# A change to a kernel

A Trainium2 kernel in raw Bass. Each change is traced through the code before it is run; then its result is given, and at the end why.

## The inputs

The reference program's inputs, by name, type and shape:

~~~text
L0_attn_x: float32 [1, 2048, 512]
L0_attn_W_qkv: float32 [512, 1536]
L0_attn_b_qkv: float32 [1536]
L0_attn_W_out: float32 [512, 512]
L0_attn_b_out: float32 [512]
L0_ffn_W1: float32 [2048, 512]
L0_ffn_W2: float32 [512, 2048]
L0_ffn_W3: float32 [2048, 512]
L0_c: float32 [1, 512]
L0_wmod: float32 [512, 3072]
L1_attn_Wq: float32 [512, 512]
L1_attn_bq: float32 [512]
L1_attn_Wk: float32 [512, 512]
L1_attn_bk: float32 [512]
L1_attn_Wv: float32 [512, 512]
L1_attn_bv: float32 [512]
L1_attn_Wo: float32 [512, 512]
L1_attn_bo: float32 [512]
L1_ffn_gate_w: float32 [1408, 512]
L1_ffn_up_w: float32 [1408, 512]
L1_ffn_down_w: float32 [512, 1408]
L1_ffn_gate_s: float32 [1408]
L1_ffn_up_s: float32 [1408]
L1_ffn_down_s: float32 [512]
L1_c: float32 [1, 512]
L1_wmod: float32 [512, 3072]
~~~

## The kernel

This version passes the check below. Parts that the changes do not touch are left out, as marked.

~~~python
from contextlib import ExitStack
import concourse.bass as bass
from concourse import mybir
F32 = mybir.dt.float32
F32R = mybir.dt.float32r
BF16 = mybir.dt.bfloat16
ALU = mybir.AluOpType
ACT = mybir.ActivationFunctionType
AX_X = mybir.AxisListType.X
P = 128
S = 2048
D = 512
HEADS = 16
HD = D // HEADS
G = HEADS // 4
KT = D // P
T = S // P
NB = S // 512
TB = 512 // P
H0 = 2048
# ... lines 21 to 25 left out
BIASROW = 3 * HD
def build_program(nc, a, out):
    with ExitStack() as whole:
# ... lines 29 to 44 left out
        banks = whole.enter_context(nc.psum_tensor("banks", [P, 8, 512], F32))
        bank = [banks[:, i, :] for i in range(8)]
# ... lines 47 to 50 left out
        early = sb(whole, "early_weights", [P, KT * D])
# ... lines 52 to 59 left out
        w2_mixed = dram("w2_mixed", [H0, D])
# ... lines 61 to 70 left out
        class Norm:
# ... lines 72 to 89 left out
            def cols(self, b):
                at = 512 * (b % 2 if self.used else b)
                return slice(at, at + 512)
            def half_stats_vector(self, dve, b, half):
                for t in (2 * half, 2 * half + 1):
                    nc.vector.bn_stats(self.stats[:, t, :], self.src(b, t)).then_inc(self.stats_done, 1)
            def stats_vector(self, dve, b, halves=(0, 1)):
# ... lines 97 to 103 left out
                nc.vector.tensor_scalar(self.ve[:, q, :], self.mv[:, q, :, 1], LN_EPS, None,
                                        ALU.add).then_inc(self.stats_done, 1)
# ... lines 106 to 109 left out
            def z_vector(self, dve, b):
# ... lines 111 to 116 left out
                for t in range(TB):
                    nc.vector.tensor_scalar(self.z[:, b % self.zbufs, t, :], self.src(b, t), self.mv[:, q, t, 0:1],
                                            self.rstd[:, q, t:t + 1], ALU.subtract,
                                            ALU.mult).then_inc(self.z_ready, 1)
            def tensor(self, pe, b):
                pe.wait_ge(self.z_ready, TB * (b + 1))
                for k in range(KT):
# ... lines 124 to 126 left out
                    for t in range(TB):
                        last = nc.tensor.transpose(bank[i % 2][:, t * P:(t + 1) * P],
                                                   self.z[:, b % self.zbufs, t, k * P:(k + 1) * P], ident[:])
                    last.then_inc(self.turned, 1)
            def h_scalar(self, act, b):
                def hi(k):
# ... lines 133 to 136 left out
                    nc.scalar.copy(self.ht[0][:, k, self.cols(b)], self.h[:, i % 2, :]).then_inc(self.hi_ready, 1)
                for k in range(KT):
# ... lines 139 to 142 left out
                    nc.scalar.activation(self.h[:, i % 2, :], bank[i % 2][:], ACT.Identity,
# ... lines 144 to 147 left out
            def split_vector(self, dve, b):
                for k in range(KT):
                    i, cols = KT * b + k, self.cols(b)
                    if k % 2:
                        dve.wait_ge(self.h_ready, i + 1)
                        nc.vector.tensor_copy(self.ht[0][:, k, cols], self.h[:, i % 2, :]).then_inc(self.hi_ready, 1)
                    dve.wait_ge(self.hi_ready, i + 1)
                    nc.vector.tensor_tensor(self.ht[1][:, k, cols], self.h[:, i % 2, :],
                                            self.ht[0][:, k, cols], ALU.subtract).then_inc(self.ht_ready, 1)
        HALF = 6
        def product(dst, lhs, rhs, n, first=True, last=True, before=None, behind=None):
            for i in range(n):
# ... lines 160 to 163 left out
                nc.tensor.matmul(dst, lh, rh, start=(first and i == 0), stop=False)
                nc.tensor.matmul(dst, lh, rl, start=False, stop=False)
                mm = nc.tensor.matmul(dst, ll, rh, start=False, stop=(last and i == n - 1))
                if behind and i < n - 1:
                    behind(i)
            return mm
        with ExitStack() as ctx:
# ... lines 171 to 218 left out
            w_ready = sem(ctx, "w_ready")
# ... lines 220 to 224 left out
            PER = 2 * G + TB
# ... lines 226 to 239 left out
            tokens_b = sb(whole, "tokens_b", [P, T * D], side="right")
            ctx0 = tokens_b[:, :].rearrange("p (g t) -> p g t", g=G)
            QS = 4
            KS = 7
            PS = 4
# ... lines 245 to 247 left out
                    qst.append(sb(amem, f"qst{i}", [P, 4, 512], F32R))
                kst.append(sb(amem, f"kst{i}", [P, 4, 512], F32R))
            probs = sb(amem, "probs", [P, PS, 4, 512])
            pairs_own = sb(amem, "pairs_own", [P, 4, 512])
            pairs = [early_square, pairs_own]
# ... lines 253 to 259 stand in the diff
            q_loaded = [sem(ctx, f"q_loaded{i}") for i in range(QS)]
            max_stored = [sem(ctx, f"max_stored{i}") for i in range(QS)]
            ones_ready = sem(ctx, "ones_ready")
            max_mm = sem(ctx, "max_mm")
            max_read = sem(ctx, "max_read")
# ... lines 265 to 270 left out
            probs_read = sem(ctx, "probs_read")
            pair_ready = sem(ctx, "pair_ready")
            pairs_used = sem(ctx, "pairs_used")
            fin_step = sem(ctx, "fin_step")
            ctx_done = sem(ctx, "ctx_done")
            fw_loaded = sem(ctx, "fw_loaded")
            fw_step = sem(ctx, "fw_step")
            fw_stored = sem(ctx, "fw_stored")
# ... lines 279 to 287 stand in the diff
            slots = []
            for n in range(NQ):
                for i in range(tiles_of(n)):
                    if n and i == TURN_AFTER:
                        slots.append((n - 1, tiles_of(n - 1)))
                    slots.append((n, i))
            slots.append((NQ - 1, tiles_of(NQ - 1)))
            slot_at = {slot: at for at, slot in enumerate(slots)}
            turn_at = [slot_at[(n, tiles_of(n))] for n in range(NQ)]
# ... lines 297 to 301 left out
            QUADS = quads_before(NQ)
            def schedule():
                done, per_quad = PRELUDE, []
                goals = [(quads_before(n) - LEAD, turn_at[n] + 1) for n in range(1, NQ)]
                for q in range(QUADS):
                    free = max(n for n in range(NQ) if n < QS or quads_before(n - QS + 1) + AFTER_LOAD <= q)
                    limit = slot_at[(free + 1, 0)] if free + 1 < NQ else len(slots)
# ... lines 309 to 313 left out
            def max_bank(slot):
                return bank[6 + slot % 2 if slot < PRELUDE else slot % 3]
            max_of_quad = schedule()
            max_quads = 1 + max(q for q in range(QUADS) if len(max_of_quad[q]))
            WIDE_FROM = 4 * (max_quads + (-max_quads) % 3)
            def score_bank(sh):
                return bank[(3, 4, 5, 0, 1, 2)[(sh - WIDE_FROM) % 6] if sh >= WIDE_FROM else 3 + sh % 3]
            quad_of_turn = [next((q for q in range(QUADS) if turn_at[n] in max_of_quad[q]), -1) for n in range(NQ)]
            steps = [(n, i) for n in range(NQ) for i in range(2 * (n % NB + 1))]
# ... lines 323 to 331 stand in the diff
                dst = max_bank(slot)
                if i == 0:
                    pe.wait_ge(q_loaded[n % QS], 48 * (n // QS + 1))
                    pe.wait_ge(k_loaded[n % KS], 48 * (n // KS + 1))
                if slot == 0:
                    pe.wait_ge(mod_copied, len(VECTORS))
                    pe.wait_ge(mod_read, len(VECTORS))
                elif slot == PRELUDE:
# ... lines 340 to 343 left out
                elif slot >= PRELUDE + 3:
                    pe.wait_ge(max_read, slot - 2)
                if i == tiles_of(n):
                    pe.wait_ge(max_chain, n + 1)
                    nc.tensor.transpose(dst[0:4 * TB, 0:P], neg_max[:], ident[:]).then_inc(max_mm, 1)
                    return
                ht, c = divmod(i, j + 1)
                h, t = divmod(ht, TB)
                wide = 512 if c < j else max(P * (t + 1), 2 * P)
                mm = nc.tensor.matmul(dst[:, 0:wide], qst[n % QS][0:BIASROW, h, P * t:P * t + P],
                                      kst[(NB * g + c) % KS][0:BIASROW, h, 0:wide],
                                      start=True, stop=(c < j))
                if c == j:
                    at = P * t
                    mw = 2 * P if t == 0 else P
                    mm = nc.tensor.matmul(dst[:, at:at + mw], ident16[:], mask_queries[:, 0:mw],
                                          start=False, stop=True)
                mm.then_inc(max_mm, 1)
            def max_vector(dve, slot):
                n, i = slots[slot]
                g, j = divmod(n, NB)
                dve.wait_ge(max_mm, slot + 1)
                if i == tiles_of(n):
# ... lines 367 to 371 left out
                    nc.vector.tensor_tensor(max_rows[:, 1, :], turned_max, max_rows[:, 0, :].bitcast(F32),
                                            ALU.subtract).then_inc(max_read, 1)
                    dve.wait_ge(max_read, slot + 1)
                    dve.sem_inc(rows_ready, 1)
                    return
                ht, c = divmod(i, j + 1)
# ... lines 378 to 389 left out
            def qkv_sync(sp):
# ... lines 391 to 397 left out
                def load_x(b):
                    rows = slice(TB * b, TB * b + TB)
# ... lines 400 to 411 left out
                load_x(1)
                sp.dma_start(w_raw[1], tile_rows(a["w_qkv"][1])).then_inc(w_loaded[1], 16)
                sp.dma_start(w_raw[2], tile_rows(a["w_qkv"][2])).then_inc(w_loaded[2], 16)
                load_x(2)
                load_x(3)
# ... lines 417 to 422 stand in the diff
                        pool.wait_ge(norm.z_ready, TB * NB)
                        for i in range(2):
                            nc.gpsimd.memset(kst[i][BIASROW:BIASROW + 2, :, :].bitcast(F32), 1.0).then_inc(ones_ready, 1)
                            pool.wait_ge(ones_ready, i + 1)
                    hi, lo = ((q_hi, q_lo), (k_hi, k_lo))[m // G]
# ... lines 428 to 435 stand in the diff
                pool.wait_ge(gates_stored, 16)
                for i in range(2):
                    pool.wait_ge(qk_stored[i], 32 * NB * G)
            def qkv_tensor(pe):
                def modulate(q):
                    i, second = 2 + q // 2, q % 2
                    (sums if second else products)(i)
                def products(i):
# ... lines 444 to 449 left out
                    for k in range(KT):
                        mm = nc.tensor.matmul(bank[6][32 * k:32 * k + 32, :], cwide[:, l, k, :],
                                              wmod[i % 2][:, k, :], start=True, stop=True)
                    mm.then_inc(mod_mm, 1)
                def sums(i):
# ... lines 455 to 460 left out
                    if vec in (GA, GB):
                        mm = nc.tensor.matmul(bank[7][:], picks[:], mod_parts[:, i % 2, :], start=True, stop=True)
                    else:
                        for k in range(KT):
                            mm = nc.tensor.matmul(bank[7][:, k:k + 1], mod_parts[:, i % 2, P * k:P * k + P],
                                                  picks[:, 0:1], start=True, stop=True)
                    mm.then_inc(mod_sum, 1)
                def item(b, m):
                    cols = norm.cols(b)
# ... lines 470 to 474 left out
                    if b == 0 and m % G == 0 and m:
                        pe.wait_ge(w_ready, KT + m // G)
                    def chunk_ready(k):
                        pe.wait_ge(norm.ht_ready, KT * b + k + 1)
                        if b == 0:
                            pe.wait_ge(w_ready, k + 1)
                    if n >= 4:
                        pe.wait_ge(qkv_out, n - 3)
                    dst = bank[2 + n % 4][:]
                    if m < 2 * G:
                        i, c = m // G, slice(P * (m % G), P * (m % G) + P)
                        mm = product(dst, lambda k: (w_hi[:, i, k, c], w_lo[:, i, k, c]),
                                     lambda k: (ht_hi[:, k, cols], ht_lo[:, k, cols]), KT,
                                     before=chunk_ready if m == 0 else None, behind=maxima)
                    else:
                        at = cols.start + P * (m - 2 * G)
                        c = slice(at, at + P)
                        mm = product(dst, lambda k: (ht_hi[:, k, c], ht_lo[:, k, c]),
                                     lambda k: (w_hi[:, 2, k, :], w_lo[:, 2, k, :]), KT, behind=maxima)
                    mm.then_inc(qkv_done, 1)
# ... lines 495 to 501 left out
            def qkv_scalar(act):
# ... lines 503 to 506 left out
                def copy_parts(i):
# ... lines 508 to 510 left out
                    nc.scalar.copy(mod_parts[:, i % 2, :], bank[6][:]).then_inc(mod_copied, 1)
                def item(b, m):
# ... lines 513 to 520 left out
                    nc.scalar.activation(out_hi[:, e % 2, :], bank[2 + (PER * b + m) % 4][:], ACT.Identity,
# ... lines 522 to 543 left out
            def qkv_vector(dve):
# ... lines 545 to 548 left out
                def take_sum(i):
                    l, vec = VECTORS[i]
                    dve.wait_ge(mod_sum, i + 1)
                    if vec not in (GA, GB):
                        nc.vector.tensor_scalar(mod_cols[:, l, vec, :], bank[7][:, 0:KT],
                                                1.0 if vec in (CA, CB) else 0.0, None,
                                                ALU.add).then_inc(mod_read, 1)
# ... lines 556 to 560 left out
                    nc.vector.tensor_scalar(gate_sign, bank[7][:], 0.0, 2.0, ALU.is_ge, ALU.mult).then_inc(gate_step, 1)
                    nc.vector.tensor_scalar(gate_size[:], bank[7][:], -1.0, 0.25, ALU.mult, ALU.max).then_inc(gate_step, 1)
                    dve.wait_ge(gate_step, done + 2)
                    nc.vector.tensor_tensor(gate_size[:], bank[7][:], gate_size[:], ALU.max).then_inc(gate_step, 1)
                    dve.wait_ge(gate_step, done + 3)
                    nc.vector.scalar_tensor_tensor(out=gate_rows[:, l, int(vec == GB), :], in0=gate_sign,
                                                   scalar=-1.0, in1=gate_size[:], op0=ALU.add,
                                                   op1=ALU.mult).then_inc(gate_step, 1)
                    dve.wait_ge(gate_step, done + 4)
                    dve.sem_inc(mod_read, 1)
                def item(b, m):
# ... lines 572 to 574 left out
                    src = bank[2 + n % 4][:]
                    if m < 2 * G:
# ... lines 577 to 582 left out
                        nc.vector.scalar_tensor_tensor(out=out_lo[:, e % 2, :], in0=src,
                                                       scalar=bias_cols[:, m:m + 1], in1=out_hi[:, e % 2, :],
                                                       op0=ALU.add, op1=ALU.subtract).then_inc(qkv_out, 1)
                        dve.wait_ge(qkv_out, n + 1)
                        dve.sem_inc(qk_lo_ready, 1)
                    else:
# ... lines 589 to 591 left out
                        nc.vector.tensor_tensor(v[:, TB * b + m - 2 * G, :], src, bias_v[:],
                                                ALU.add).then_inc(qkv_out, 1)
# ... lines 594 to 596 left out
                def weights(i):
                    if i == 0:
                        for k in range(KT):
                            dve.wait_ge(w_hi_ready, k + 1)
                            nc.vector.tensor_tensor(w_lo[:, 0, k, :], w_raw[0][:, k, :], w_hi[:, 0, k, :],
                                                    ALU.subtract).then_inc(w_ready, 1)
                        return
                    dve.wait_ge(w_hi_ready, KT + i)
                    nc.vector.tensor_tensor(w_lo[:, i, :, :], w_raw[i], w_hi[:, i, :, :],
                                            ALU.subtract).then_inc(w_ready, 1)
# ... lines 607 to 626 left out
            def attend_sync(sp):
                def load(n):
                    g, j = divmod(n, NB)
                    cols = slice(512 * j, 512 * j + 512)
# ... lines 631 to 634 left out
                    elif n == 2:
                        sp.wait_ge(norm.turned, KT * NB)
                    elif n == 3:
# ... lines 638 to 640 left out
                    elif n == NB:
                        for i in range(2):
                            sp.wait_ge(qk_stored[i], 32 * NB * G)
                    for part, (qs, ks) in enumerate(((q_hi, k_hi), (q_hi, k_lo), (q_lo, k_hi))):
                        rows = slice(HD * part, HD * part + HD)
                        sp.dma_start(qst[n % QS][rows, :, :].bitcast(F32),
                                     qs[g, :, cols].rearrange("(h d) t -> d h t", h=4)).then_inc(q_loaded[n % QS], 16)
                        sp.dma_start(kst[n % KS][rows, :, :].bitcast(F32),
                                     ks[g, :, cols].rearrange("(h d) t -> d h t", h=4)).then_inc(k_loaded[n % KS], 16)
# ... lines 650 to 658 left out
                                 ).then_inc(max_stored[n % QS], 16)
                for n in range(3):
                    load(n)
                rows_of_max(0)
                load(3)
                loads = [(quads_before(n - QS + 1), 1, n) for n in range(QS, NQ)]
# ... lines 665 to 700 stand in the diff
                for i in range(2, KS):
# ... lines 702 to 716 stand in the diff
                def score(s, half, h):
                    n, i = steps[s]
                    g, j = divmod(n, NB)
                    kt = 2 * i + half
                    sh = 4 * (2 * s + half) + h
                    if i == half == h == 0:
                        pe.wait_ge(max_stored[n % QS], 16 * (n // QS + 1))
                        pe.wait_ge(ones_ready, n + 1 if n < 2 else KS + 1)
                    t = kt - TB * j
                    c0 = min(first_column(n, kt), 2 * P)
                    dst = score_bank(sh)
                    if WIDE_FROM + 3 <= sh < WIDE_FROM + 6:
                        pe.wait_ge(max_read, len(slots))
                    elif sh >= WIDE_FROM + 6:
                        pe.wait_ge(exp_done, sh - 5)
                    elif sh >= 3:
# ... lines 733 to 735 left out
                    ck, at = NB * g + kt // TB, P * (kt % TB)
                    mm = nc.tensor.matmul(dst[:, c0:512], kst[ck % KS][0:BIASROW + 2, h, at:at + P],
                                          qst[n % QS][0:BIASROW + 2, h, c0:512], start=True, stop=(t < 0))
                    if t >= 0:
                        mw = 2 * P if t == 3 else P
                        mm = nc.tensor.matmul(dst[:, c0:c0 + mw], ident16[:], mask_keys[:, 2 * P - mw:2 * P],
                                              start=False, stop=True)
                    mm.then_inc(score_mm, 1)
                def phase(s, half):
                    tiles = max_of_quad[2 * s + half]
                    for h in range(4):
                        score(s, half, h)
                        for slot in tiles[len(tiles) * h // 4:len(tiles) * (h + 1) // 4]:
# ... lines 749 to 759 stand in the diff
                    g, j = divmod(n, NB)
                    diagonal = not off_diagonal(s)
                    last = i == 2 * j + 1
                    if i == 0 and n:
                        pe.wait_ge(ctx_done, n)
                    elif i == 0:
                        pe.wait_ge(max_read, PRELUDE)
                        pe.wait_ge(ones_ready, 3)
                    for half in range(2):
                        q, kt = 2 * s + half, 2 * i + half
                        c0 = first_column(n, kt)
                        pe.wait_ge(exp_done, 4 * q + 4)
                        for h in range(4):
                            at = HD * (4 * g + h)
                            mm = nc.tensor.matmul(bank[6][HD * h:HD * h + HD, c0:512], v[:, kt, at:at + HD],
                                                  probs[:, q % PS, h, c0:512], start=(kt == 0),
                                                  stop=(last and half == 1))
                        if not diagonal:
# ... lines 778 to 791 stand in the diff
                        sum_pair(s - 2)
                    if s:
                        context(s - 1)
                    phase(s, 1)
                context(len(steps) - 1)
            def attend_scalar(act):
                for s, (n, i) in enumerate(steps):
                    for half in range(2):
                        q = 2 * s + half
                        c0 = P * max(2 * i + half - TB * (n % NB), 0)
                        for h in range(4):
                            sh = 4 * q + h
# ... lines 804 to 811 stand in the diff
                def final_tile(n):
                    return pairs_own[:, 0, :] if n == NQ - 1 else early_gate[:]
                def finalize(n, part):
                    g, j = divmod(n, NB)
                    tile = final_tile(n)
                    if part == 0:
                        dve.wait_ge(probs_read, quads_before(n + 1))
                        nc.vector.transpose(tile, bank[7][:]).then_inc(fin_step, 1)
                    elif part == 1:
                        dve.wait_ge(fin_step, 3 * n + 1)
                        nc.vector.reciprocal(turned_rec[:], tile.rearrange("p (b a) -> p b a", a=32)[:, :, 0]).then_inc(fin_step, 1)
                    elif part == 2:
                        dve.wait_ge(fin_step, 3 * n + 2)
# ... lines 825 to 832 stand in the diff
                    for slot in max_of_quad[2 * s]:
                        max_vector(dve, slot)
                    tiles = max_of_quad[2 * s + 1]
                    for part in range(4):
                        if n and i == 0:
# ... lines 838 to 840 left out
                for part in range(4):
                    finalize(NQ - 1, part)
# ... lines 843 to 865 left out
        def project_out(ctx, tag, there, next_w, bias, src, src_ready, res_ready):
# ... lines 867 to 876 left out
            w_ready = sem(ctx, tag + "w_ready")
# ... lines 878 to 882 left out
            class Parts:
# ... lines 884 to 886 left out
                def next_sync(sp):
                    sp.wait_ge(w_ready, KT)
# ... lines 889 to 894 left out
                def weights_vector(dve):
                    def lo(k):
                        dve.wait_ge(w_hi_s, k + 1)
                        nc.vector.tensor_tensor(w_lo[:, k, :], raw[:, k, :], w_hi[:, k, :], ALU.subtract).then_inc(w_ready, 1)
# ... lines 899 to 906 left out
                def bias_gpsimd(pool):
                    pool.wait_ge(bias_gated, 1)
                    for t in range(T):
                        res_ready(pool, t)
                        nc.gpsimd.tensor_tensor(x[:, t, :], x[:, t, :], bias_row[:], ALU.add).then_inc(xb_ready, 1)
                def half(i):
                    return src[:, :, 2 * P * i:2 * P * i + 2 * P]
                def hi_scalar(act, i):
# ... lines 915 to 917 left out
                    nc.scalar.copy(c_hi[:, i % 2, :, :], Parts.half(i)).then_inc(hi_s, 1)
                def lo_vector(dve, i):
                    dve.wait_ge(hi_s, i + 1)
                    nc.vector.tensor_tensor(c_lo[:, i % 2, :, :], Parts.half(i), c_hi[:, i % 2, :, :],
                                            ALU.subtract).then_inc(c_ready, 1)
                def tensor(pe, i):
                    pe.wait_ge(c_ready, i + 1)
                    for t in range(2):
# ... lines 926 to 928 left out
                        c = slice(P * t, P * t + P)
                        for g in range(G):
                            if n == 0:
                                pe.wait_ge(w_ready, g + 1)
                            mm = product(bank[2 + n % 4][:], lambda _: (c_hi[:, i % 2, g, c], c_lo[:, i % 2, g, c]),
                                         lambda _: (w_hi[:, g, :], w_lo[:, g, :]), 1, first=(g == 0), last=(g == G - 1))
                        mm.then_inc(proj, 1)
                def add_vector(dve, i):
                    for n in (2 * i, 2 * i + 1):
                        dve.wait_ge(proj, n + 1)
                        dve.wait_ge(xb_ready, n + 1)
                        nc.vector.tensor_tensor(x[:, n, :], bank[2 + n % 4][:], x[:, n, :], ALU.add).then_inc(x_ready, 1)
# ... lines 941 to 993 left out
        def feed_forward(tag, layer, there, gate_w, up_w, down_w, hidden, ht, gate_s=None, up_s=None,
# ... lines 995 to 998 left out
            steps = [(s, b) for s in range(len(segs)) for b in range(NB)]
# ... lines 1000 to 1002 left out
            with ExitStack() as ctx:
# ... lines 1004 to 1046 left out
                with nc.Block() as block:
                    @block.sync
                    def _(sp):
# ... lines 1050 to 1071 left out
                        if store is not None:
                            last = len(steps) - NB
                            for b in range(NB):
                                for t in range(TB):
                                    sp.wait_ge(x_added, TB * (last + b) + t + 1)
# ... lines 1077 to 1080 left out
                    def _(pe):
# ... lines 1082 to 1089 left out
                        def up(k):
                            s, b = steps[k]
                            cols = slice(512 * b, 512 * b + 512)
                            for c in range(len(segs[s])):
# ... lines 1094 to 1097 left out
                                for m in range(2):
                                    if s and b == 0 and c == 0:
                                        pe.wait_ge(gu_ready, gu_before(s) + m + 1)
                                    mm = product(bank[2 * (u % 2) + m][:],
# ... lines 1102 to 1104 left out
                                mm.then_inc(up_mm, 1)
# ... lines 1106 to 1177 left out
                    def _(dve):
                        def weights(s):
                            w = len(segs[s]) * P
                            for piece, (m, ks) in enumerate(gu_pieces(s)):
                                dve.wait_ge(gu_hi, gu_before(s) + piece + 1)
                                nc.vector.tensor_tensor(wl[m][:, s % 2, ks, 0:w], raws(s)[m][:, ks, 0:w],
                                                        wh[m][:, s % 2, ks, 0:w], ALU.subtract).then_inc(gu_ready, 1)
                            if mixed:
                                dve.wait_ge(b_hi_s, s + 1)
                                nc.vector.tensor_tensor(dl[:, s % 2, :, :], raw_d, dh[:, s % 2, :, :], ALU.subtract).then_inc(b_ready, 1)
                            else:
                                dve.wait_ge(d_loaded, 16 * (s + 1))
                        def down_weights(s, c):
# ... lines 1191 to 1195 left out
                            src = bank[7][:] if mixed else raw_d[:, c, :]
                            nc.vector.tensor_tensor(down[:, c, :], src, drow, ALU.mult).then_inc(down_s_, 1)
# ... lines 1198 to 1200 left out
                            nc.vector.tensor_tensor(dl[:, s % 2, c, :], down[:, c, :], dh[:, s % 2, c, :],
                                                    ALU.subtract).then_inc(d_ready, 1)
                        def hidden_lo(k, c):
                            u = ubase[k] + c
                            dve.wait_ge(hh_s, u + 1)
                            nc.vector.tensor_tensor(hl[:, k % 2, c, :], act_[:, u % 2, :], hh[:, k % 2, c, :],
                                                    ALU.subtract).then_inc(hl_s, 1)
                        def add_x(k, tiles=range(TB)):
                            s, b = steps[k]
                            for t in tiles:
# ... lines 1211 to 1215 left out
                                nc.vector.tensor_tensor(xt, bank[4 + n % 3][:], xt, ALU.add).then_inc(x_added, 1)
                        weights(0)
                        dve.wait_ge(gate_loaded, 16)
                        if mixed:
                            nc.vector.tensor_scalar(drow, gate, float(H0) ** -0.5, None, ALU.mult).then_inc(drow_ready, 1)
# ... lines 1221 to 1299 left out
        with ExitStack() as ffn:
# ... lines 1301 to 1304 left out
            with ExitStack() as ctx:
# ... lines 1306 to 1324 left out
                w_ready = sem(ctx, "w5_ready")
# ... lines 1326 to 1336 left out
                PER = G + 2 * TB
# ... lines 1338 to 1342 left out
                with nc.Block() as block:
                    @block.sync
                    def _(sp):
# ... lines 1346 to 1353 left out
                        sp.wait_ge(w_ready, KT)
# ... lines 1355 to 1360 left out
                    def _(pool):
                        for k in range(KT):
                            pool.wait_ge(w_hi_ready, k + 1)
                            nc.gpsimd.tensor_tensor(w_lo[:, 0, k, :], w_raw[0][:, k, :], w_hi[:, 0, k, :],
                                                    ALU.subtract).then_inc(w_ready, 1)
                    @block.tensor
                    def _(pe):
                        def kv_step(i):
                            pe.wait_ge(k_ready, i + 1)
                            pe.wait_ge(read5, PER * (i // TB) + G + 2 * (i % TB) + 2)
                            for g in range(G):
                                first = i == 0 and g % 2 == 0
                                mm = nc.tensor.matmul(bank[6 + g // 2][:, (g % 2) * kv_cols:(g % 2 + 1) * kv_cols],
                                                      k_tile[:, i % 2, P * g:P * g + P], v_tile[:, i % 2, g, :],
                                                      start=first, stop=(i == T - 1), skip_group_check=True)
                            mm.then_inc(kv_mm, 1)
                        def item(b, m):
                            cols, n = norm.cols(b), PER * b + m
                            if n >= 4:
                                pe.wait_ge(read5, n - 3)
                            def chunk_ready(k):
                                pe.wait_ge(norm.ht_ready, KT * b + k + 1)
                                if b == 0:
                                    pe.wait_ge(w_ready, k + 1)
                            dst = bank[2 + n % 4][:]
                            if m < G:
                                c = slice(P * m, P * m + P)
                                mm = product(dst, lambda k: (w_hi[:, 0, k, c], w_lo[:, 0, k, c]),
                                             lambda k: (ht_hi[:, k, cols], ht_lo[:, k, cols]), KT,
                                             before=chunk_ready if m == 0 else None)
                            else:
                                i = 1 + (m - G) % 2
                                if b == 0 and m < G + 2:
                                    pe.wait_ge(w_ready, KT + i)
                                at = cols.start + P * ((m - G) // 2)
                                c = slice(at, at + P)
                                mm = product(dst, lambda k: (ht_hi[:, k, c], ht_lo[:, k, c]),
                                             lambda k: (w_hi[:, i, k, :], w_lo[:, i, k, :]), KT)
                            mm.then_inc(proj5, 1)
# ... lines 1400 to 1441 left out
                    def _(dve):
                        def weights(i):
                            dve.wait_ge(w_hi_ready, KT + i)
                            dve.wait_ge(w_ready, KT + i - 1)
                            nc.vector.tensor_tensor(w_lo[:, i, :, :], w_raw[i], w_hi[:, i, :, :],
                                                    ALU.subtract).then_inc(w_ready, 1)
                        def item(b, m):
                            n = PER * b + m
                            if m < G:
# ... lines 1451 to 1453 left out
                                if b == 0 and m == 0:
                                    dve.wait_ge(w_ready, KT + 2)
# ... lines 1456 to 1461 left out
                            if (m - G) % 2 == 0:
                                if i >= 2:
                                    dve.wait_ge(k_ready, i - 1)
                                nc.vector.tensor_tensor(k_biased[:, i % 2, :], bank[2 + n % 4][:], bk[:],
                                                        ALU.add).then_inc(read5, 1)
                            else:
                                if i >= 2:
                                    dve.wait_ge(kv_mm, i - 1)
                                nc.vector.tensor_tensor(v_tile[:, i % 2, :, 0:P],
                                                        bank[2 + n % 4][:].rearrange("p (g e) -> p g e", g=G),
                                                        bv[:].rearrange("p (g e) -> p g e", g=G),
                                                        ALU.add).then_inc(read5, 1)
# ... lines 1474 to 1485 left out
                        for g in range(G):
                            src = bank[6 + g // 2][:, (g % 2) * kv_cols:(g % 2 + 1) * kv_cols]
# ... lines 1488 to 1491 left out
            with ExitStack() as ctx:
# ... lines 1493 to 1496 left out
                at = qt
# ... lines 1498 to 1514 left out
                def zb_step(pe, i):
                    b, g = divmod(i, G)
                    dst = use_bank(pe, ("zb", i))
# ... lines 1518 to 1538 left out
                def in_two_parts(step):
                    def steps(engine, b, part):
# ... lines 1541 to 1545 left out
                with nc.Block() as block:
# ... lines 1547 to 1556 left out
                    def _(pe):
                        for g in range(G):
                            for b in range(NB):
                                last = nc.tensor.matmul(bank[7][32 * b:32 * b + 32, :], k_sum[:, g, :],
# ... lines 1561 to 1668 left out
~~~

## The check

Each version is built for the chip and then run in the instruction-level simulator with its race detector on. The run must end, and the outputs must be finite and agree with the reference within bounds. A version can fail by a data race, a semaphore race, a deadlock, NaN or inf, wrong values, a read of memory that it has not written, or a refusal by the build. The simulator fills memory that was never written with NaN and refuses most reads of bytes that still belong to an earlier tile. The race detector takes semaphore waits and drains, with what follows from them, as order. Queue order serves between TensorE's matmuls and transposes, except in the row-tile case below; on another engine it does not order a compute instruction's write after an earlier compute instruction's read, whatever the distance. It also counts as data races, when nothing orders them, two engines on one PSUM bank and 32-partition quadrant, reads included; two matmuls from different row tiles of one tiling mode into one bank and quadrant; and two Pool instructions in which different Q7 cores both read or both write the same 16 partitions, the cores being counted from each operand's start partition. A wait on an engine's compute instruction covers its earlier compute instructions. Most reads of SBUF or PSUM bytes last written under another tensor's name are refused, padding included.

## Change 1, to the kernel above

~~~diff
--- before.py
+++ after.py
@@ -253,7 +253,7 @@
             ones = sb(amem, "ones", [P, HD])
             turned_rec = sb(amem, "turned_rec", [P, TB * 4])
             FW = 64
-            fw = [tokens_b[:, 6144 + 1024 * i:7168 + 1024 * i].rearrange("p (c d) -> p c d", c=H0 // P)
+            fw = [early[:, FW * (H0 // P) * i:FW * (H0 // P) * (i + 1)].rearrange("p (c d) -> p c d", c=H0 // P)
                   for i in range(2)]
             NQ = G * NB
             k_loaded = [sem(ctx, f"k_loaded{i}") for i in range(KS)]
@@ -279,9 +279,6 @@
             def quads_before(n):
                 g, j = divmod(n, NB)
                 return g * (2 * NB * (NB + 1)) + 2 * j * (j + 1)
-            def off_before(n):
-                g, j = divmod(n, NB)
-                return g * (NB * (NB - 1)) + j * (j - 1)
             def tiles_of(n):
                 return 4 * TB * (n % NB + 1)
             TURN_AFTER = 4
@@ -323,9 +320,13 @@
             def off_diagonal(s):
                 n, i = steps[s]
                 return i < 2 * (n % NB)
-            def off_index(s):
+            pair_index = {}
+            for s, (n, i) in enumerate(steps):
+                if off_diagonal(s) or n % NB or i:
+                    pair_index[s] = len(pair_index)
+            def pair_column(s):
                 n, i = steps[s]
-                return off_before(n) + i
+                return P * max(2 * i + 1 - TB * (n % NB), 0)
             def max_tensor(pe, slot):
                 n, i = slots[slot]
                 g, j = divmod(n, NB)
@@ -417,6 +418,30 @@
                 for i in range(2, len(VECTORS)):
                     load_mod(i)
             def qkv_gpsimd(pool):
+                w2 = a["w2t"].rearrange("(c p) d -> p c d", p=P)
+                w2m = w2_mixed.rearrange("(c p) d -> p c d", p=P)
+                SLICES = D // FW
+                def load_columns(c):
+                    if c == 0:
+                        pool.wait_ge(w_ready, KT + 2)
+                    pool.dma_start(fw[c % 2], w2[:, :, FW * c:FW * c + FW]).then_inc(fw_loaded, 16)
+                def butterfly(c, r, odd):
+                    if r == odd == 0:
+                        pool.wait_ge(fw_loaded, 16 * (c + 1))
+                        if c:
+                            pool.wait_ge(fw_stored, 16 * c)
+                    if odd == 0:
+                        pool.wait_ge(fw_step, 8 * c + 2 * r)
+                    half = 1 << r
+                    src = fw[(c + r) % 2].rearrange("p (a b h) d -> p a b (h d)", b=2, h=half)
+                    dst = fw[(c + r + 1) % 2].rearrange("p (a b h) d -> p a b (h d)", b=2, h=half)
+                    nc.gpsimd.tensor_tensor(dst[:, :, odd, :], src[:, :, 0, :], src[:, :, 1, :],
+                                            ALU.subtract if odd else ALU.add).then_inc(fw_step, 1)
+                def finish_columns(c):
+                    pool.wait_ge(fw_step, 8 * c + 8)
+                    pool.dma_start(w2m[:, :, FW * c:FW * c + FW], fw[c % 2]).then_inc(fw_stored, 16)
+                    if c + 1 < SLICES:
+                        load_columns(c + 1)
                 for e in range(NB * 2 * G):
                     b, m = e // (2 * G), e % (2 * G)
                     if e == 3 * 2 * G:
@@ -428,8 +453,21 @@
                     cols = slice(512 * b, 512 * b + 512)
                     pool.wait_ge(qk_hi_ready, e + 1)
                     pool.dma_start(hi[m % G, :, cols], out_hi[:, e % 2, :].bitcast(F32)).then_inc(qk_stored[e % 2], 16)
+                    c, r = divmod(e - 4, 4)
+                    if c >= 0:
+                        butterfly(c, r, 0)
                     pool.wait_ge(qk_lo_ready, e + 1)
                     pool.dma_start(lo[m % G, :, cols], out_lo[:, e % 2, :].bitcast(F32)).then_inc(qk_stored[e % 2], 16)
+                    if c >= 0:
+                        butterfly(c, r, 1)
+                        if r == 3:
+                            finish_columns(c)
+                    elif r == 3:
+                        load_columns(0)
+                for r in range(4):
+                    butterfly(SLICES - 1, r, 0)
+                    butterfly(SLICES - 1, r, 1)
+                finish_columns(SLICES - 1)
                 pool.wait_ge(gate_step, 4 * 4)
                 pool.dma_start(gates.rearrange("(one r) d -> one r d", one=1),
                                gate_rows[0:1, :, :, :].rearrange("p l g d -> p (l g) d")).then_inc(gates_stored, 16)
@@ -665,36 +703,20 @@
                 turns = [(quad_of_turn[n], 0, n) for n in range(1, NQ)]
                 for _, is_load, n in sorted(loads + turns):
                     (load if is_load else rows_of_max)(n)
-                sp.wait_ge(pairs_used, off_before(NQ))
+                sp.wait_ge(pairs_used, len(pair_index))
                 sp.wait_ge(ctx_done, NQ - 1)
                 load_early_projection(sp, a["w_out0"], 0)
             def attend_gpsimd(pool):
-                w2 = a["w2t"].rearrange("(c p) d -> p c d", p=P)
-                w2m = w2_mixed.rearrange("(c p) d -> p c d", p=P)
-                def load_columns(s):
-                    cols = slice(FW * s, FW * s + FW)
-                    if s:
-                        pool.wait_ge(fw_stored, 16 * s)
-                    pool.dma_start(fw[0], w2[:, :, cols]).then_inc(fw_loaded, 16)
-                def butterflies(s):
-                    cols = slice(FW * s, FW * s + FW)
-                    pool.wait_ge(fw_loaded, 16 * (s + 1))
-                    for r in range(4):
-                        half = 1 << r
-                        src = fw[r % 2].rearrange("p (a b h) d -> p a b (h d)", b=2, h=half)
-                        dst = fw[1 - r % 2].rearrange("p (a b h) d -> p a b (h d)", b=2, h=half)
-                        nc.gpsimd.tensor_tensor(dst[:, :, 0, :], src[:, :, 0, :], src[:, :, 1, :], ALU.add).then_inc(fw_step, 1)
-                        nc.gpsimd.tensor_tensor(dst[:, :, 1, :], src[:, :, 0, :], src[:, :, 1, :], ALU.subtract).then_inc(fw_step, 1)
-                        pool.wait_ge(fw_step, 8 * s + 2 * r + 2)
-                    pool.dma_start(w2m[:, :, cols], fw[0]).then_inc(fw_stored, 16)
                 def add_pair(s):
-                    o = off_index(s)
+                    o, c0 = pair_index[s], pair_column(s)
+                    if o == 0:
+                        pool.wait_ge(fw_stored, 16 * (D // FW))
                     if o >= 2:
                         pool.wait_ge(pairs_used, o - 1)
                     for h in range(4):
                         pool.wait_ge(exp_done, 4 * (2 * s + 1) + h + 1)
-                        nc.gpsimd.tensor_tensor(pairs[o % 2][:, h, :], probs[:, 2 * s % PS, h, :],
-                                                probs[:, (2 * s + 1) % PS, h, :], ALU.add).then_inc(pair_ready, 1)
+                        nc.gpsimd.tensor_tensor(pairs[o % 2][:, h, c0:512], probs[:, 2 * s % PS, h, c0:512],
+                                                probs[:, (2 * s + 1) % PS, h, c0:512], ALU.add).then_inc(pair_ready, 1)
                 pool.wait_ge(qkv_done, PER * NB)
                 pool.wait_ge(qkv_out, PER * NB)
                 nc.gpsimd.memset(ones[:], 1.0).then_inc(ones_ready, 1)
@@ -702,15 +724,8 @@
                     pool.wait_ge(ones_ready, i + 1)
                     nc.gpsimd.memset(kst[i][BIASROW:BIASROW + 2, :, :].bitcast(F32), 1.0).then_inc(ones_ready, 1)
                 pool.wait_ge(ones_ready, KS + 1)
-                mixed_at = {n: s for s, n in enumerate((0, 1, 2, 4, 5, 6, 8, 9))}
-                for s, (n, i) in enumerate(steps):
-                    if i == 0 and n in mixed_at:
-                        load_columns(mixed_at[n])
-                    if off_diagonal(s):
-                        add_pair(s)
-                    elif i == 2 * (n % NB) and n in mixed_at:
-                        butterflies(mixed_at[n])
-                pool.wait_ge(fw_stored, 16 * (D // FW))
+                for s in pair_index:
+                    add_pair(s)
             def attend_tensor(pe):
                 def first_column(n, kt):
                     return P * max(kt - TB * (n % NB), 0)
@@ -749,11 +764,11 @@
                             max_tensor(pe, slot)
                 def sum_pair(s):
                     n, i = steps[s]
-                    o = off_index(s)
+                    o, c0 = pair_index[s], pair_column(s)
                     pe.wait_ge(pair_ready, 4 * (o + 1))
                     for h in range(4):
-                        mm = nc.tensor.matmul(bank[7][HD * h:HD * h + HD, :], ones[:], pairs[o % 2][:, h, :],
-                                              start=(i == 0), stop=False)
+                        mm = nc.tensor.matmul(bank[7][HD * h:HD * h + HD, c0:512], ones[:], pairs[o % 2][:, h, c0:512],
+                                              start=(i == 0), stop=(i == 2 * (n % NB) + 1))
                     mm.then_inc(pairs_used, 1)
                 def context(s):
                     n, i = steps[s]
@@ -778,14 +793,18 @@
                             mm.then_inc(probs_read, 1)
                     if not diagonal:
                         return
-                    for half in range(2):
+                    paired = s in pair_index
+                    for half in range(1 if paired else 2):
                         q, kt = 2 * s + half, 2 * i + half
                         c0 = first_column(n, kt)
+                        c1 = c0 + P if paired else 512
                         for h in range(4):
-                            mm = nc.tensor.matmul(bank[7][HD * h:HD * h + HD, c0:512], ones[:],
-                                                  probs[:, q % PS, h, c0:512], start=(kt == 0),
-                                                  stop=(last and half == 1))
+                            mm = nc.tensor.matmul(bank[7][HD * h:HD * h + HD, c0:c1], ones[:],
+                                                  probs[:, q % PS, h, c0:c1], start=(kt == 0), stop=False)
                         mm.then_inc(probs_read, 1)
+                    if paired:
+                        sum_pair(s)
+                        pe.sem_inc(probs_read, 1)
                 for s, (n, i) in enumerate(steps):
                     phase(s, 0)
                     if s >= 2 and off_diagonal(s - 2):
@@ -804,8 +823,8 @@
                             act.wait_ge(score_mm, sh + 1)
                             if q >= PS and h == 0:
                                 act.wait_ge(probs_read, q - PS + 1)
-                            if q >= PS and off_diagonal(s - 2):
-                                act.wait_ge(pair_ready, 4 * off_index(s - 2) + h + 1)
+                            if s - 2 in pair_index:
+                                act.wait_ge(pair_ready, 4 * pair_index[s - 2] + h + 1)
                             nc.scalar.activation(probs[:, q % PS, h, c0:512], score_bank(sh)[:, c0:512],
                                                  ACT.Exp, scale=SCALE).then_inc(exp_done, 1)
             def attend_vector(dve):
@@ -825,8 +844,6 @@
                         nc.vector.transpose(tile, turned_rec[:].unsqueeze(2).broadcast_to([P, 4 * TB, 32])).then_inc(fin_step, 1)
                     else:
                         dve.wait_ge(fin_step, 3 * n + 3)
-                        if n == 3 * NB:
-                            dve.wait_ge(fw_stored, 16 * (D // FW))
                         nc.vector.tensor_tensor(ctx0[:, g, 512 * j:512 * j + 512], bank[6][:], tile,
                                                 ALU.mult).then_inc(ctx_done, 1)
                 for s, (n, i) in enumerate(steps):
~~~

### Trace

1. The diff in order.
- `fw` moves from `tokens_b[:, 6144...]` to two halves of `early`.
- `off_before` and `off_index` give way to `pair_index` and `pair_column`.
- `qkv_gpsimd` gains `load_columns`, `butterfly` and `finish_columns`, using `fw_loaded`, `fw_step`, `fw_stored` and waiting on `w_ready`.
- `attend_sync` waits for `pairs_used` at `len(pair_index)`.
- `attend_gpsimd` loses the butterflies, and `add_pair` works from column `c0` and first waits for `fw_stored`.
- `sum_pair` uses `c0:512` of bank 7 and a new stop flag.
- `context` sums only a 128-column strip on paired diagonal steps, then calls `sum_pair(s)` and `pe.sem_inc(probs_read, 1)`.
- `attend_scalar` waits on `pair_ready` for every paired step.
- `finalize` loses its `fw_stored` wait.

2. Space of `fw`: `FW * (H0 // P)` is 64*16 = 1024 columns, and two halves fill 2048 = `KT * D`, the width of `early`. The view (c=16, d=64) is the old shape. It fits with no growth.

3. Who holds `early` before the first load? The lines that bind `w_raw` are left out. `load_columns(0)` waits `w_ready >= KT + 2`, which arrives after all three `w_lo` subtractions, each of which itself waits for its `w_hi`. Any raw weights there have been consumed.

4. Can that wait hang? Pool stops at e=3 after issuing both stores of e=3. DVE must reach `weights(2)` without needing a store of e=4 or later. Where `weights(2)` is called lies in lines left out, so nothing is held against it.

5. Butterflies by hand. c runs 0..6 for e=4..31, and c=7 runs in the tail: 8 slices. For c=0, r=0 reads fw[0] and writes fw[1]; r=3 reads fw[1] and writes fw[0]; fw[0] is stored after `fw_step >= 8`. `load_columns(1)` then fills fw[1], whose readers are covered by the same wait. c=1, r=0 writes fw[0] after `fw_stored >= 16`. For c=7, r=3 writes fw[1], stored after 64. Each even half waits `8 * c + 2 * r`, covering both previous halves; the odd half writes disjoint columns. All operands are SBUF starting at partition 0, so each core keeps its own partitions. `add_pair` at o=0 waits `fw_stored >= 128` before touching `pairs[0]`. This closes the move, and `ctx0` no longer shares bytes with `fw`, so the wait dropped from `finalize` guarded nothing else shown.

6. Pair indices. Each g has 2+4+6+8 = 20 steps, less the one with j=0, i=0, so 19 pairs; four groups give 76, with indices 0..75. For i=2j the pair column is 128, and for i=2j+1 it is 384. Off-diagonal steps give 0. ACT writes `probs` from 128*max(kt-4j, 0), so at i=2j the halves start at 0 and 128 and the pair reads 128:512 of both. At i=2j+1 they start at 256 and 384 and the pair reads 384:512. No unwritten column is read.

7. Bank 7 sums. For j=0: i=0 starts 0:512, then adds 128:512; i=1 adds strip 256:384 and pair 384:512. For j=1: `sum_pair` at i=0 starts the bank, i=1 accumulates, i=2 adds strip 0:128 and pair 128:512, i=3 adds 256:384 and 384:512. The lagging call `sum_pair(s - 2)` precedes `context(s - 1)`, so pair order holds. The values and start flags are right; the last stop lands on 384:512, as the old kt=3 matmul did.

8. Can the pair waits form a cycle? `context(s)` needs pair s, which needs exponentials of s and `pairs_used` for index o-2. ACT needs pair s only at step s+2. PE runs `context(s)` in iteration s+1 after `phase(s + 1, 0)`, which does not depend on ACT's step s+2. No cycle appears.

9. What does the count of `probs_read` now certify? A paired diagonal step gives one increment from the strip matmul by `then_inc`, then `sum_pair(s)`, whose last matmul increments only `pairs_used`, then `pe.sem_inc(probs_read, 1)`. The total is still 160. The last increment hangs on no matmul. The Trainium skill's page "PSUM — Partial Sum Buffer" states that a sequencer-only increment may fire while a preceding matmul is in flight, since the sequencer waits only for dispatch. Does a PE wait stand between? `sum_pair` waits `pair_ready` before its matmuls, and nothing after them. DVE's own `sem_inc` calls, by contrast, follow waits such as `dve.wait_ge(max_read, slot + 1)`.

10. Who relies on it? `finalize(0, 0)` waits `probs_read >= quads_before(1)` = 4: two from s=0, the strip of s=1, and the `sem_inc` after `sum_pair(1)`. It then runs `nc.vector.transpose(tile, bank[7][:])`. The four pair matmuls into bank 7 columns 384:512, one per 32-partition quadrant, have no completion behind that 4. DVE takes no `pairs_used` wait in the printed `finalize`. The strip matmul's increment precedes them and cannot cover them. So PE writes and DVE reads one bank and quadrant without order.

11. The same hole at the end: index 75 is odd, so the last pair sits in `pairs_own`, and `final_tile(NQ - 1)` is `pairs_own[:, 0, :]`. `finalize(15, 0)` writes it after `probs_read >= 160`, again the `sem_inc`, while the h=0 matmul may still read it.

12. A further effect: the `sem_inc` can land before the strip matmul's own increment.

13. Weighing. Butterflies, column ranges and accumulation hold. The unbacked `pe.sem_inc` leaves the DVE read of bank 7 unordered with the pair matmuls in every query block, from n=0 on. The forecast is a data race on bank 7. Doubt remains over whether the detector takes that increment as ordered behind earlier TensorE instructions.

Verdict before the run: it fails with a data race (chance of passing: 30 in 100).

### Result

The version failed with a data race.

~~~text
PsumBankConflict: PSUM bank conflict (core 0): DVE READ(banks) and the earlier PE WRITE(banks) both use PSUM bank 7, partitions 0-31, and nothing orders them: the earlier instruction is PE instruction #923 and engine DVE is only synchronized with PE instructions through #922.
Prior Instruction I-2445 :  PE Matmult wait:S[pair_ready]>=4 out=[dt.float32@banks_set+3968:[[4096, 32], [1, 128]]] in=[dt.float32@early_weights_set+384:[[2048, 128], [1, 128]], dt.float32@ones_set:[[32, 128], [1, 32]]] start_tensor_calc=False stop_tensor_calc=True tile_size=(128, 32) tile_position=(0, 0) 
Current Instruction I-9522 : DVE StreamTranspose wait:S[probs_read]>=4 out=[dt.float32@early_gate_set:[[512, 128], [1, 512]]] in=[dt.float32@banks_set+3584:[[4096, 128], [1, 512]]]  update:S[fin_step]++1
~~~

## Trying a fix

Steps 9 and 10 found this: PE #923 (I-2445) is pair 0's h=0 matmul into columns 384:512 of bank 7; DVE's I-9522 waits `probs_read` at 4, supplied by the unbacked `pe.sem_inc`. Here that increment is made to follow completion; waiting on `pairs_used` also cures step 11.

~~~diff
--- before.py
+++ after.py
@@ -805,4 +805,5 @@
                     if paired:
                         sum_pair(s)
+                        pe.wait_ge(pairs_used, pair_index[s] + 1)
                         pe.sem_inc(probs_read, 1)
                 for s, (n, i) in enumerate(steps):
~~~

Pairs are summed in index order, so `pairs_used` reaches `pair_index[s] + 1` exactly when this step's last matmul completes. The wait covers the strip and all four pair matmuls, so bank 7, `pairs_own` and the count of `probs_read` are ordered. PE waits only for matmuls it has already issued, so no cycle arises. The remaining risk is a second fault later in the run, in lines left out; it weighs little. Chance of passing: 87 in 100.

The patched version passed the check.

The pass confirms the cure: `pe.sem_inc(probs_read, 1)` now follows the completion of the strip and pair matmuls, and the check found no second fault; the patched version was not run on a chip. The printed waits order steps 11 and 12 too, though no run tested either alone. The patch also holds every later PE instruction until the pair matmuls complete. No other `pe.sem_inc` is printed.

## Why change 1 failed

The deciding rule is on the Trainium skill's PSUM page: a sequencer-only increment signals the dispatch of earlier matmuls, not their completion.

Before the change, the last `probs_read` increment of a diagonal step sat on its last bank 7 matmul through `mm.then_inc(probs_read, 1)`. A wait on that instruction covered the earlier matmuls as well.

A chip would be exposed too: by the same page, an overlapping TensorE write and VectorE read of one bank and quadrant raise `PSUM_COLLISION` and return wrong data. Whether they overlap in time there is not run.

The trace in hindsight. The forecast was right, and steps 9 and 10 decided it. Recounting gives the same 76 pairs, last index 75, and 160 increments. Step 3 rested on the unseen binding of `w_raw`, and step 4 on the unseen call of `weights(2)`; the pass of the patched version holds nothing against either. Step 13's doubt is settled: the detector does not count an unbacked `pe.sem_inc` as completion of earlier matmuls. Step 11 names a further hazard, not run on its own. In the patched version the wait on `pairs_used` puts the increment behind the strip's own increment and behind the last read of `pairs_own`.

To carry over. When a bare `sem_inc` on an engine's queue stands for that engine's earlier instructions, look for a wait on their own completion, or a drain, between them and whatever next overwrites what they read or touches what they write. Without one, or a wait on a later compute instruction of that engine, the count is reached but the data is not covered for another engine.
